# A change to a kernel

A Trainium2 kernel in raw Bass for eight cores. Each change is traced through the code before it is run; then its result is given, and at the end why.

## The inputs

From the reference program:

~~~python
kernel_name = 'mk_hybrid_d1_jaxref_r4_8e6346'
~~~

The reference program's inputs, by name, type and shape, before any split over the cores:

~~~text
L0_attn_a_x: float32 [16, 512, 256]
L0_attn_a_time_maa_x: float32 [1, 1, 256]
L0_attn_a_time_maa_w: float32 [1, 1, 256]
L0_attn_a_time_maa_k: float32 [1, 1, 256]
L0_attn_a_time_maa_v: float32 [1, 1, 256]
L0_attn_a_time_maa_r: float32 [1, 1, 256]
L0_attn_a_maa_w1: float32 [256, 128]
L0_attn_a_maa_w2: float32 [4, 32, 256]
L0_attn_a_decay_w1: float32 [256, 64]
L0_attn_a_decay_w2: float32 [64, 256]
L0_attn_a_time_decay: float32 [1, 1, 256]
L0_attn_a_time_faaaa: float32 [1, 16, 1, 1, 16]
L0_attn_a_Wr: float32 [256, 256]
L0_attn_a_Wk: float32 [256, 256]
L0_attn_a_Wv: float32 [256, 256]
L0_attn_a_Wo: float32 [256, 256]
L0_attn_a_ln_g: float32 [256]
L0_attn_a_ln_b: float32 [256]
L0_attn_b_Wq: float32 [256, 256]
L0_attn_b_Wk: float32 [256, 256]
L0_attn_b_Wv: float32 [256, 256]
L0_attn_b_Wb: float32 [256, 8]
L0_attn_b_ln_w: float32 [256]
L0_attn_b_ln_b: float32 [256]
L0_ffn_router_weight: float32 [16, 256]
L0_ffn_e_bias: float32 [16]
L0_ffn_gate_w: float32 [16, 128, 256]
L0_ffn_up_w: float32 [16, 128, 256]
L0_ffn_down_w: float32 [16, 256, 128]
L0_ffn_sh_gate_w: float32 [256, 256]
L0_ffn_sh_up_w: float32 [256, 256]
L0_ffn_sh_down_w: float32 [256, 256]
~~~

## The kernel

This version passes the check below. Parts that the changes do not touch are left out, as marked.

~~~python
import concourse.bass as bass
from concourse import mybir
from contextlib import ExitStack
CORES, ROWS, T, C = 8, 2, 512, 256
P = 128
NT = T // P
NH = C // P
E, EH = 16, 128
NS = 2
NE = NS + E
SLOTS = 4
RH, RN, RQ = 16, 16, 64
DH, DN, DQ = 8, 32, 32
DB = DQ // 2
DG = T // DQ
EPS = 1e-5
BIG = 1e9
FULL = 2.0 ** 15
XS = FULL / C ** 0.5
ROUTE = 2.5
HS = FULL / (C * ROUTE)
TINY = 1e-30
CONST32 = {"ident": 128, "before": 128, "after": 128, "earlier": RQ, "chunks": 2, "heads8": 8,
# ... lines 24 to 45 stand in the diff
    project.0.2 pairs.0.0 turn.0.1 rank_experts.0 +1 project.0.3 +1 pairs.0.1 turn.0.2 +5 weigh.0 +1 parts.0
    pairs.0.2 turn.0.3 +2 pairs.0.3 +12 invert.0.1.0 +2 invert.0.1.1 invert.0.2.0 invert.0.2.1 +1 invert.0.3.0
    invert.0.3.1 invert.0.4.0 +4 invert.0.4.1 +2 invert.0.5.0 +2 invert.0.5.1 +2 invert.0.6.0 invert.0.6.1
    invert.0.7.0 +2 invert.0.7.1 invert.0.8.0 invert.0.8.1 +3 invert.0.9.0 invert.0.9.1 +1 invert.0.10.0
    invert.0.10.1 invert.0.11.0 invert.0.11.1 +7 invert.0.12.0 invert.0.12.1 invert.0.13.0 invert.0.13.1 +5
    invert.0.14.0 +1 invert.0.14.1 +5 invert.0.15.0 invert.0.15.1 cross.0.0.0 +1 cross.0.0.1 +6 cross.0.1.0
    cross.0.1.1 +4 cross.0.2.0 cross.0.2.1 cross.0.3.0 +1 cross.0.3.1 +4 cross.0.4.0 +1 cross.0.4.1 +1
    cross.0.5.0 +1 cross.0.5.1 +1 cross.0.6.0 +5 cross.0.6.1 +5 cross.0.7.0 cross.0.7.1 +15 ffn_out.0 norm_x2.1
    apply.0.0 apply.0.1 project_in.1 key_state.0.0 project.1.0 query.0.0 update.0.0 project.1.1 key_state.0.1
    query.0.1 update.0.1 turn.1.0 project.1.2 key_state.0.2 query.0.2 pairs.1.0 turn.1.1 update.0.2 project.1.3
    pairs.1.1 key_state.0.3 query.0.3 turn.1.2 update.0.3 key_state.0.4 query.0.4 update.0.4 finish.0.0.0
    pairs.1.2 finish.0.0.1 key_state.0.5 turn.1.3 query.0.5 update.0.5 key_state.0.6 finish.0.0.2 finish.0.0.3
    finish.0.0.4 query.0.6 pairs.1.3 update.0.6 key_state.0.7 query.0.7 update.0.7 key_state.0.8 finish.0.1.0
    query.0.8 update.0.8 finish.0.1.1 finish.0.1.2 key_state.0.9 query.0.9 update.0.9 key_state.0.10 query.0.10
    invert.1.1.0 invert.1.1.1 invert.1.2.0 finish.0.1.3 invert.1.2.1 invert.1.3.0 invert.1.3.1 invert.1.4.0
    update.0.10 invert.1.4.1 invert.1.5.0 invert.1.5.1 invert.1.6.0 key_state.0.11 query.0.11 invert.1.6.1
    invert.1.7.0 invert.1.7.1 finish.0.1.4 invert.1.8.0 invert.1.8.1 invert.1.9.0 invert.1.9.1 invert.1.10.0
    update.0.11 invert.1.10.1 invert.1.11.0 invert.1.11.1 invert.1.12.0 finish.0.2.0 invert.1.12.1
    key_state.0.12 query.0.12 update.0.12 key_state.0.13 invert.1.13.0 finish.0.2.1 invert.1.13.1 finish.0.2.2
    query.0.13 update.0.13 invert.1.14.0 key_state.0.14 query.0.14 finish.0.2.3 invert.1.14.1 invert.1.15.0
    invert.1.15.1 update.0.14 cross.1.0.0 finish.0.2.4 key_state.0.15 query.0.15 cross.1.0.1 cross.1.1.0
    update.0.15 finish.0.3.0 cross.1.1.1 cross.1.2.0 finish.0.3.1 cross.1.2.1 cross.1.3.0 cross.1.3.1
    finish.0.3.2 cross.1.4.0 finish.0.3.3 finish.0.3.4 cross.1.4.1 cross.1.5.0 cross.1.5.1 cross.1.6.0
    cross.1.6.1 cross.1.7.0 ffn_turn.1 route.1 cross.1.7.1 rank_groups.1 +10 rank_experts.1 +1 apply.1.0
    apply.1.1 key_state.1.0 weigh.1 query.1.0 parts.1 update.1.0 +2 key_state.1.1 +1 query.1.1 update.1.1 +5
    key_state.1.2 query.1.2 update.1.2 +2 key_state.1.3 query.1.3 +2 update.1.3 key_state.1.4 query.1.4
    update.1.4 +4 key_state.1.5 query.1.5 update.1.5 finish.1.0.0 finish.1.0.1 +2 finish.1.0.2 +1 finish.1.0.3
    +1 key_state.1.6 +3 query.1.6 +1 update.1.6 +1 key_state.1.7 +2 query.1.7 finish.1.0.4 +1 update.1.7 +1
    finish.1.1.0 +2 key_state.1.8 query.1.8 update.1.8 finish.1.1.1 +1 key_state.1.9 query.1.9 update.1.9 +2
    key_state.1.10 +2 query.1.10 update.1.10 +1 key_state.1.11 +2 finish.1.1.2 finish.1.1.3 query.1.11
    update.1.11 +1 finish.1.1.4 +3 key_state.1.12 +1 finish.1.2.0 +1 finish.1.2.1 query.1.12 update.1.12 +5
    key_state.1.13 query.1.13 update.1.13 +1 finish.1.2.2 finish.1.2.3 +1 key_state.1.14 +5 query.1.14 +2
    finish.1.2.4 update.1.14 +2 key_state.1.15 +1 query.1.15 update.1.15 finish.1.3.0 +1 finish.1.3.1
    finish.1.3.2 +6 finish.1.3.3 finish.1.3.4 +7 ffn_turn.2 +3 route.2 +3 rank_groups.2 +12 rank_experts.2 +3
    ffn_out.1 +5 weigh.2 +2 parts.2 +101 ffn_out.2
"""
def experts_in_order(k):
    for e in range(NE):
        yield from (("g", k, e, 0), ("g", k, e, 1), ("u", k, e, 0), ("u", k, e, 1))
        if e > 0:
            yield from (("d", k, e - 1, 0), ("d", k, e - 1, 1))
    yield from (("d", k, NE - 1, 0), ("d", k, NE - 1, 1))
def ordered(schedule):
    order, items = [], []
    for word in schedule.split():
        if word[0] == "+":
            order += [next(items[0]) for _ in range(int(word[1:]))]
            continue
        name, *numbers = word.split(".")
        numbers = [int(n) for n in numbers]
        if name == "ffn_out":
            order += list(items.pop(0))
        elif name == "ffn_turn":
            items.append(experts_in_order(numbers[0]))
        order.append((name, *numbers))
    return order
ORDER_1, ORDER_2 = ordered(SCHEDULE_1), ordered(SCHEDULE_2)
def follow(order, *stages):
    for step in order:
        for named in stages:
            if step[0] in named:
                named[step[0]](*step[1:])
class Ring:
    def __init__(self, sem, tag, banks, names):
        self.banks, self.turn = banks, {name: n for n, name in enumerate(names)}
        self.filled = sem(f"{tag}_filled")
        self.emptied = [sem(f"{tag}{i}_emptied") for i in range(3)]
    def take(self, pe, name):
        n = self.turn[name]
        if n >= 3:
            pe.wait_ge(self.emptied[n % 3], n // 3)
        return self.banks[n % 3]
    def bank(self, name):
        return self.banks[self.turn[name] % 3]
    def wait_fill(self, eng, name):
        eng.wait_ge(self.filled, self.turn[name] + 1)
        return self.bank(name)
    def empty(self, name):
        return self.emptied[self.turn[name] % 3]
# ... lines 125 to 130 left out
def hybrid_layers(nc, x, maa, maa_w1, maa_w2, decay_w1, decay_w2, time_decay, u_col, w_rkvo, ln_a,
# ... lines 132 to 137 left out
    with ctx:
# ... lines 139 to 210 left out
        class Ffn:
# ... lines 212 to 280 left out
            def pe_down(self, pe, k, e, part):
                self.wait(pe, "lo", k, e + 1)
                if (e, part) == (0, 0) and k > 0:
                    self.wait(pe, "res", k, 0)
                for t in (2 * part, 2 * part + 1):
# ... lines 286 to 290 left out
                if part == 1:
# ... lines 292 to 294 left out
            def on_tensor(self, pe):
                return {"ffn_turn": lambda k: self.pe_turn(pe, k), "route": lambda k: (self.pe_gate_bank(pe, k), self.pe_route(pe, k)),
                        "parts": lambda k: self.pe_parts(pe, k), "g": lambda k, e, a: self.pe_gate(pe, k, e, a),
                        "u": lambda k, e, a: self.pe_up(pe, k, e, a),
                        "d": lambda k, e, part: self.pe_down(pe, k, e, part)}
# ... lines 300 to 310 left out
            def on_sync(self, sp):
                return {"parts": lambda k: self.sp_parts(sp, k),
# ... lines 313 to 341 left out
            def on_scalar(self, act):
                return {"ffn_turn": lambda k: self.act_turn(act, k), "route": lambda k: self.act_route(act, k),
                        "parts": lambda k: self.act_parts(act, k), "g": lambda k, e, a: self.act_gate(act, k, e, a),
                        "d": lambda k, e, part: self.act_hi(act, k, e) if (e, part) == (NE - 1, 0) else None}
# ... lines 346 to 352 left out
            def on_gpsimd(self, pool):
                return {"g": lambda k, e, a: self.lo_step(pool, True, k, e - 1) if e > 0 and a == 0 else None,
                        "d": lambda k, e, part: self.lo_step(pool, True, k, e) if (e, part) == (NE - 1, 0) else None}
# ... lines 356 to 360 left out
            def dve_ranks(self, dve, link, k, values, n, low, ranks_out):
# ... lines 362 to 367 left out
                lo = low.rearrange("p (a b) -> p a b", b=n).unsqueeze(1).to_broadcast([P, NT, n, n])
# ... lines 369 to 412 left out
                        self.wait(dve, self.gated, k, e + 1)
                        self.wait(dve, f"spread{r % SLOTS}", k, 16 * (r // SLOTS + 1))
                        dve.tensor_tensor(th, th, self.spread[r % SLOTS], ALU.mult).then_inc(self.s["wd"], 1)
                    return
                if e < NS:
                    self.wait(dve, self.gated, k, e + 1)
                else:
                    self.wait(dve, "wd", k, e - NS + 1)
                self.wait(dve, "u", k, e + 1)
                if e >= 1 or k > 0:
                    self.wait(dve, "lo", k, e)
                dve.scalar_tensor_tensor(self.h[:, :], UBK[:, :], self.up_factor[:, e:e + 1], th, ALU.mult, ALU.mult).then_inc(self.s["h"], 1)
            def dve_out(self, dve, k):
                xr = X[self.runs[k][0]]
                for n, bank in enumerate((YA, YB)):
                    self.wait(dve, *(("ya", k, 1), ("dn", k, NE))[n])
                    dve.scalar_tensor_tensor(xr[:, 2 * n:2 * n + 2, :], bank[:, :].rearrange("p (t c) -> p t c", c=C),
                                             FO[:, :], xr[:, 2 * n:2 * n + 2, :], ALU.mult, ALU.add).then_inc(self.s["res"], 1)
            def on_vector(self, dve, link):
                return {"ffn_turn": lambda k: self.dve_turn(dve, k),
                        "rank_groups": lambda k: self.dve_rank_groups(dve, link, k),
                        "rank_experts": lambda k: self.dve_rank_experts(dve, link, k),
                        "weigh": lambda k: self.dve_weigh(dve, link, k),
                        "g": lambda k, e, a: self.dve_gate(dve, k, e, a),
                        "u": lambda k, e, a: self.dve_up(dve, k, e, a),
                        "d": lambda k, e, part: self.lo_step(dve, False, k, e) if (e, part) == (NE - 1, 0) else None,
                        "ffn_out": lambda k: self.dve_out(dve, k)}
        with ExitStack() as stack:
            sem = Sems(stack)
            def t(name, shape, dt=f32):
                return sb(name, shape, dt, stack)
            MAA = t("MAA", [P, 5, NH])
            W1, W2 = t("W1", [P, NH, P]), t("W2", [P, C])
            DW1, DWM = t("DW1", [P, NH, 64]), t("DWM", [P, RH])
            UC, UB = t("UC", [P, NH]), t("UB", [P, NH, P])
            WR = t("WR", [P, 4, NH, C])
            LNA = t("LNA", [P, 2, NH])
            GD32, U32 = t("gate_down32", [P, NE * C]), t("up32", [P, NE * C])
            G32, U32v = (w[:, :].rearrange("p (a n) -> p a n", a=NH) for w in (GD32, U32))
            D32 = GD32[:, :].rearrange("p (e n) -> p e n", e=NE)
            wd = WD[:, :, :, :].rearrange("p s e n -> p (s e n)")
            SQ = wd.bitcast(f32).rearrange("p (a n) -> p a n", a=NH)
            SQ16 = wd.bitcast(bf16).rearrange("p (m a n) -> p m a n", m=2, a=NH)
            ONE = t("one", [P, 1], bf16)
            WARM = t("warm", [P, 2])
            N2, RN_, NM = (t(n, [P, 2 * NE]) for n in ("norm2", "rnorm", "norm"))
            MX, MB = t("mx", [2 * NE, 1]), t("mb", [2 * NE, P])
            MS, RS, NN, RR = (t(n, [P, 2 * NE]) for n in ("ms", "rs", "nn", "rr"))
            DM, DX, DSQ, DR = (t(n, [P, 1]) for n in ("dm", "dx", "dsq", "dr"))
            DM2 = t("dm2", [P, NH])
            DXB = t("dxb", [1, P])
            XT, XX = t("xt", [P, NH, T + 1]), t("xx", [P, NH, T])
            TM, DT = t("tm", [P, T]), t("dt", [P, T])
            XF = t("xf", [P, 2, NH, T])
            u32_parts = [U32[:, n * NH * T:(n + 1) * NH * T] for n in range(3)]
            KK, VV = ([t(n, [P, NT, C])[:, :, :], u32_parts[m].rearrange("p (t c) -> p t c", c=C)]
                      for m, n in enumerate(("k", "v")))
            RT = [t("rT", [P, NH, T])[:, :, :], u32_parts[2].rearrange("p (a t) -> p a t", a=NH)]
            WE, DEC, WS = ([t(f"{n}{row}", shape) for row in range(ROWS)] for n, shape in (
                ("we", [P, NT * RH]), ("dec", [P, 2, NT * RH]), ("ws", [P, NH, NT, 2])))
            WX = [N[row][:, :, :].rearrange("p t c -> p (t c)") for row in range(ROWS)]
            KT, PR = t("kT", [P, NH, T]), t("rk", [P, NH, T])
            RX = t("rx", [P, NH, 8, P])
            WM, EW = t("wm", [P, 2, 512]), t("ew", [P, 2, 2, 512])
            KWP = t("kwp", [P, 2, C])
            S = t("s", [P, 2, NH, P])
            SM, Y, YN, YT, DV = t("sm", [P, NH, P]), t("y", [P, C]), t("yn", [P, C]), t("yT", [P, C]), t("dv", [P, C])
            ystats, ymv, yve = (t(n, [P, NT, k]) for n, k in (("yst", 6), ("ymv", 2), ("yve", 2)))
            DW2, TD = YN[0:64, :], YT[0:1, :]
            d_chain, p_zero, d_weights, warm = sem("dve_chain"), sem("pool_cleared"), sem("decay_weights"), sem("warm_tile")
            ld_consts, ld_mix, ld_proj, ld_route = (sem("loaded_" + n) for n in ("consts", "mix", "projections", "router"))
            x_in = [sem(f"x{row}_loaded") for row in range(ROWS)]
            w_in = [sem(n) for n in ("gate_loaded", "up_loaded", "down_loaded")]
            w = sem.group("w", "sq norm root pow turn max rs scaled hi lo dn dsq most dpow dscaled dhi done")
            R = [sem.group(f"r{row}", "xt xx mixin m half mixed dt we wx dec ws k v r kt prod rx0 rx1 wm e p used kw s yv yr yn yt")
                 for row in range(ROWS)]
            norms = Norms(sem, [("x", *s[1:]) if s[0] == "norm_x" else ("y", *s[1:]) for s in ORDER_1
                                if s[0] in ("norm_x", "project_y")])
# ... lines 491 to 497 stand in the diff
                        "intra": [("diag", *n), ("kv", *n)], "inter": [("y", *n)],
                        "turn_y": [("yT", *n)], "project_y": [("o", *n)]}.get(name) or []
            def fills_of(on_second):
                return [name for s in ORDER_1 for name in fills(s) if on_second_ring(s) == on_second]
            def on_second_ring(step):
                return step[1] == 1 and step[0] in ("mix_in", "mix_first", "mix", "use", "decay_rates", "decays")
            first, second = Ring(sem, "ring", banks[5:], fills_of(False)), Ring(sem, "ffn_ring", banks[:3], fills_of(True))
            def early(row):
                return second if row == 1 else first
            late = first
            ffn = Ffn(sem, stack, "fa", [(0, (norms.done[0], 1 + NT), True)],
                      big=(GD32[:, 0:1024].rearrange("p (a t) -> p a t", a=NH),
                           GD32[:, 1024:2048].bitcast(f16).rearrange("p (s a t) -> p s a t", s=2, a=NH),
                           GD32[:, 2048:3072].bitcast(f16).rearrange("p (b s t) -> p b s t", b=2, s=2),
                           GD32[:, 3072:3584], GD32[:, 3584:4096],
                           [GD32[:, 4096:4608]] + [U32[:, 3072 + n * T:3584 + n * T] for n in range(3)]),
                      first_waits=((w["lo"], 4 * NH), (w["done"], 2), (ld_route, 2 * 16)),
                      before_route={0: lambda pe: second.wait_empty(pe)})
            with nc.Block() as block:
                @block.sync
                def _(sp):
                    sp.dma_start(X[0][:, :, :], x_rows[0]).then_inc(x_in[0], 16)
                    sp.dma_start(CC32[:, :], c32).then_inc(ld_consts, 16)
                    for dst, src in ((MAA[:, :, :], maa.rearrange("p (f a) -> p f a", a=NH)),
                                     (W1[:, :, :], maa_w1.rearrange("(a p) n -> p a n", p=P)),
                                     (W2[:, :], maa_w2.rearrange("f k n -> (f k) n")),
                                     (DW1[:, :, :], decay_w1.rearrange("(a p) n -> p a n", p=P)),
                                     (DW2, decay_w2), (TD, time_decay.unsqueeze(0)), (UC[:, :], u_col)):
                        sp.dma_start(dst, src).then_inc(ld_mix, 16)
                    for dst, src in ((WR[:, :, :, :], w_rkvo.rearrange("f (a p) n -> p f a n", p=P)),
                                     (LNA[:, :, :], ln_a.rearrange("p (f a) -> p f a", a=NH)),
                                     (CC16[:, :], c16)):
                        sp.dma_start(dst, src).then_inc(ld_proj, 16)
                    sp.dma_start(G32, gate.rearrange("(a p) n -> p a n", p=P)).then_inc(w_in[0], 16)
                    sp.dma_start(U32v, up.rearrange("(a p) n -> p a n", p=P)).then_inc(w_in[1], 16)
                    sp.dma_start(X[1][:, :, :], x_rows[1]).then_inc(x_in[1], 16)
                    sp.dma_start(WRT[:, :, :], router.rearrange("(a p) n -> p a n", p=P)).then_inc(ld_route, 16)
                    sp.dma_start(EB[:, :], e_bias.unsqueeze(0).to_broadcast([P, E])).then_inc(ld_route, 16)
                    sp.wait_ge(w["hi"], NH)
                    sp.wait_ge(w["lo"], 2 * NH)
                    sp.dma_start(D32, down.rearrange("e p n -> p e n")).then_inc(w_in[2], 16)
                    follow(ORDER_1, ffn.on_sync(sp))
                @block.tensor
                def _(pe):
                    def norms_sum(m):
                        pe.wait_ge(p_zero, 1)
                        pe.wait_ge(w["sq"], NH * (m + 1))
                        for e in range(NE):
                            for a in range(NH):
                                last = pe.matmul(YA[:, m * NE + e:m * NE + e + 1], SQ16[:, m, a, e * EH:e * EH + EH],
                                                 ONE[:, :], start=a == 0, stop=a == NH - 1)
                        last.then_inc(w["norm"], 1)
                    def norms_turn():
                        pe.wait_ge(ld_consts, 16)
                        pe.wait_ge(w["turn"], 1)
                        pe.transpose(YA[0:2 * NE, P:2 * P], NM[:, :], ident[:, :]).then_inc(w["norm"], 1)
                    def norms_max():
                        pe.wait_ge(w["max"], 1)
                        pe.matmul(YA[:, 2 * P:2 * P + 2 * NE], MB[:, :], ident[0:2 * NE, 0:2 * NE], start=True, stop=True)\
                          .then_inc(w["norm"], 1)
                    def down_turn():
                        pe.wait_ge(w["turn"], 2)
                        pe.transpose(YB[0:1, 0:P], DM[:, :], ident[:, :]).then_inc(w["norm"], 1)
                    def down_max():
                        pe.wait_ge(w["max"], 2)
                        pe.matmul(YB[:, P:P + 1], DXB[:, :], ident[0:1, 0:1], start=True, stop=True).then_inc(w["norm"], 1)
                    def mix_in(row):
                        pe.wait_ge(ld_consts, 16)
                        pe.wait_ge(norms.done[row], 1)
                        for a in range(NH):
                            b = early(row).take(pe, ("x", row, a))
                            for i in range(NT):
                                last = pe.transpose(b[:, i * P:i * P + P], N[row][:, i, a * P:a * P + P], ident[:, :])
                            last.then_inc(early(row).filled, 1)
                    def mix_first(row):
                        b = early(row).take(pe, ("m", row))
                        pe.wait_ge(ld_mix, 7 * 16)
                        for a in range(NH):
                            pe.wait_ge(R[row]["mixin"], a + 1)
# ... lines 577 to 587 stand in the diff
                        ring, xf = early(row), XF[:, f % 2, :, :]
                        if f == 0:
                            b = ring.take(pe, (row, "dt"))
                            for a in range(NH):
                                last = pe.matmul(b[0:64, :], DW1[:, a, :], xf[:, a, :], start=a == 0, stop=a == NH - 1)
                            last.then_inc(ring.filled, 1)
                        elif f < 3:
                            for n in range(2):
                                b = ring.take(pe, (row, f"{'_kv'[f]}{n}"))
                                for j in range(2):
                                    i = 2 * n + j
                                    for a in range(NH):
                                        last = pe.matmul(b[:, j * C:j * C + C], xf[:, a, i * P:i * P + P],
                                                         WR[:, f, a, :], start=a == 0, stop=a == NH - 1)
                                last.then_inc(ring.filled, 1)
                        else:
                            for n in range(NH):
                                b = ring.take(pe, (row, f"r{n}"))
                                for a in range(NH):
                                    last = pe.matmul(b[:, :], WR[:, 0, a, n * P:n * P + P], xf[:, a, :],
                                                     start=a == 0, stop=a == NH - 1)
                                last.then_inc(ring.filled, 1)
                    def decay_rates(row):
                        b = early(row).take(pe, ("w", row))
                        pe.wait_ge(d_weights, 1)
                        pe.wait_ge(R[row]["dt"], 1)
                        for i in range(NT):
                            last = pe.matmul(b[:, i * RH:i * RH + RH], DT[:, i * P:i * P + P], DWM[:, :],
                                             start=True, stop=True)
                        last.then_inc(early(row).filled, 1)
                    def decays(row):
                        b = early(row).take(pe, ("dec", row))
                        pe.wait_ge(R[row]["we"], 1)
                        pe.matmul(b[:, 0:64], K32["before"][:, :], WE[row][:, :], start=True, stop=True)
                        pe.matmul(b[:, 64:128], K32["after"][:, :], WE[row][:, :], start=True, stop=True)
                        pe.wait_ge(R[row]["wx"], 1)
                        for i in range(NT):
                            for a in range(NH):
                                rates = WX[row][:, i * C + a * P:i * C + a * P + P]
                                at = 128 + a * 8 + 2 * i
                                last = pe.matmul(b[:, at:at + 2], rates, K32["chunks"][:, :], start=True, stop=True)
                        last.then_inc(early(row).filled, 1)
                    def prep(row):
                        pe.wait_ge(R[row]["k"], 2)
                        for a in range(NH):
                            b = late.take(pe, ("kT", row, a))
                            for i in range(NT):
                                last = pe.transpose(b[:, i * P:i * P + P], KK[row][:, i, a * P:a * P + P], ident[:, :])
                            last.then_inc(late.filled, 1)
                    def args(row, i):
                        for n in range(2):
                            b = late.take(pe, ("arg", row, i, n))
                            pe.matmul(b[:, :], identb[:, :], K16["forbid"][:, :], start=True, stop=False)
                            pe.wait_ge(R[row]["wm"], 2 * i + n + 1)
                            pe.matmul(b[:, :], K32["after"][:, :], WM[:, n, :], start=False, stop=True)\
                              .then_inc(late.filled, 1)
                    def scores(row, i):
                        pe.wait_ge(R[row]["kt"], 2)
                        pe.wait_ge(R[row]["rx0"], i + 1)
                        pe.wait_ge(R[row]["rx1"], i + 1)
                        for a in range(NH):
                            b = late.take(pe, ("score", row, i, a))
                            for c in range(2):
                                at = i * P + c * RQ
                                last = pe.matmul(b[c * RQ:c * RQ + RQ, :], KT[:, a, at:at + RQ],
                                                 RX[:, a, :, c * RQ:c * RQ + RQ], start=True, stop=True)
                            last.then_inc(late.filled, 1)
                    def carried(row, i, c):
                        b, at = late.bank(("y", row, i)), i * P + c * RQ
                        pe.wait_ge(R[row]["s"], 2 * i + c + 1)
                        for a in range(NH):
                            last = pe.matmul(b[c * RQ:c * RQ + RQ, C + a * P:C + a * P + P],
                                             RT[row][:, a, at:at + RQ], S[:, c, a, :], start=True, stop=True)
                        return last
                    def intra(row, i):
                        b = late.take(pe, ("diag", row, i))
                        pe.wait_ge(d_weights, 1)
                        pe.wait_ge(R[row]["prod"], 1)
                        for a in range(NH):
                            last = pe.matmul(b[:, a * P:a * P + P], PR[:, a, i * P:i * P + P], UB[:, a, :],
                                             start=True, stop=True)
                        last.then_inc(late.filled, 1)
                        b = late.take(pe, ("kv", row, i))
# ... lines 671 to 677 left out
                        last.then_inc(late.filled, 1)
                        b = late.take(pe, ("y", row, i))
                        pe.wait_ge(R[row]["p"], 2 * i + 2)
                        for h in range(RH):
                            for c in range(2):
                                rows = slice(c * RQ, c * RQ + RQ)
# ... lines 684 to 687 left out
                    def inter(row, i):
                        carried(row, i, 1).then_inc(late.filled, 1)
                    def turn_y(row, i):
                        b = late.take(pe, ("yT", row, i))
# ... lines 692 to 694 left out
                        last.then_inc(late.filled, 1)
                    def project_y(row, i):
                        b = late.take(pe, ("o", row, i))
# ... lines 698 to 701 left out
                        last.then_inc(late.filled, 1)
                    stages = dict(norms_sum=norms_sum, norms_turn=norms_turn, norms_max=norms_max, down_turn=down_turn,
                                  down_max=down_max, mix_in=mix_in, mix_first=mix_first, mix=mix, use=use,
                                  decay_rates=decay_rates, decays=decays, prep=prep, args=args, scores=scores,
                                  intra=intra, inter=inter, turn_y=turn_y, project_y=project_y)
                    follow(ORDER_1, ffn.on_tensor(pe), stages)
                @block.scalar
                def _(act):
                    def squares(m):
# ... lines 711 to 713 left out
                    def high(m, a):
# ... lines 715 to 722 left out
                    def down_square():
                        act.wait_ge(w["dn"], 2)
                        act.activation(SQ[:, :, :].rearrange("p a n -> p (a n)"), GD32[:, :], ACT.Square).then_inc(w["dsq"], 1)
                    def down_parts(n):
                        half = slice(NE // 2 * n, NE // 2 * (n + 1))
                        act.wait_ge(w["dscaled"], 1)
                        act.copy(WD[:, 0, half, :], D32[:, half, :]).then_inc(w["dhi"], 1)
                    def mix_in(row):
# ... lines 731 to 737 left out
                    def mix_first(row):
                        b = early(row).wait_fill(act, ("m", row))
                        act.activation(TM[:, :], b[:, :], ACT.Tanh).then_inc(R[row]["m"], 1)
                        act.wait_ge(R[row]["m"], 1)
                        act.sem_inc(early(row).empty(("m", row)), 1)
                    def use(row, f):
# ... lines 744 to 765 left out
                    def decay_rates(row):
# ... lines 767 to 770 left out
                    def decays(row):
# ... lines 772 to 778 left out
                    def prep(row):
# ... lines 780 to 786 left out
                    def args(row, i):
# ... lines 788 to 805 left out
                    def spread_first(row):
# ... lines 807 to 809 left out
                    def spread_next(row, i):
                        spread(row, i + 1)
                    def turn_y(row, i):
# ... lines 813 to 818 left out
                    stages = dict(squares=squares, high=high, down_square=down_square, down_parts=down_parts,
                                  mix_in=mix_in, mix_first=mix_first, use=use, decay_rates=decay_rates, decays=decays,
                                  prep=prep, args=args, spread_first=spread_first, spread_next=spread_next, turn_y=turn_y)
# ... lines 822 to 826 left out
                def _(dve):
                    link = linker(dve, d_chain)
                    def norms_root():
# ... lines 830 to 832 left out
                    def norms_turn():
# ... lines 834 to 838 left out
                    def norms_max():
# ... lines 840 to 842 left out
                    def factors():
# ... lines 844 to 853 left out
                    def down_norms(n):
                        half = slice(NE // 2 * n, NE // 2 * (n + 1))
# ... lines 856 to 858 left out
                    def down_most(a):
                        dve.wait_ge(w["dsq"], 1)
                        dve.tensor_reduce(DM2[:, a:a + 1], SQ[:, a, :], AX.X, ALU.max).then_inc(w["most"], 1)
                    def down_turn():
                        dve.wait_ge(w["most"], NH)
                        dve.tensor_reduce(DM[:, :], DM2[:, :], AX.X, ALU.max).then_inc(w["turn"], 1)
                    def down_max():
# ... lines 866 to 869 left out
                    def down_root():
                        dve.wait_ge(w["norm"], 6)
                        dve.tensor_copy(DSQ[:, :], YB[:, P:P + 1]).then_inc(w["root"], 1)
                    def down_scale():
# ... lines 874 to 878 left out
                    def down_parts(n):
                        half = slice(NE // 2 * n, NE // 2 * (n + 1))
                        dve.wait_ge(w["dhi"], n + 1)
                        dve.tensor_tensor(WD[:, 1, half, :], D32[:, half, :], WD[:, 0, half, :], ALU.subtract).then_inc(w["done"], 1)
                    def decay_weights():
# ... lines 884 to 895 left out
                    def norm_x(row):
# ... lines 897 to 899 left out
                    def mix_in(row):
# ... lines 901 to 911 left out
                    def mix(row, f):
# ... lines 913 to 915 left out
                        for a in range(NH):
                            b = ring.wait_fill(dve, ("mix", row, f, a))
# ... lines 918 to 920 left out
                            dve.sem_inc(ring.empty(("mix", row, f, a)), 1)
                        xf = XF[:, f % 2, :, :]
                        dve.tensor_tensor(xf, xf, XT[:, :, 1:T + 1], ALU.add).then_inc(R[row]["mixed"], 1)
                    def decay_rates(row):
# ... lines 925 to 927 left out
                    def prep(row):
# ... lines 929 to 932 left out
                    def scores(row, i):
# ... lines 934 to 940 left out
                    def intra(row, i):
# ... lines 942 to 963 left out
                    def inter(row, i):
# ... lines 965 to 975 left out
                    def norm_y(row, i):
# ... lines 977 to 984 left out
                    def project_y(row, i):
# ... lines 986 to 989 left out
                    def norm_x1(row, i):
                        norms.standardise(dve, row, (i, i + 1), ("y", row, i))
                    stages = dict(norms_root=norms_root, norms_turn=norms_turn, norms_max=norms_max,
                                  factors=factors, down_norms=down_norms, down_most=down_most, down_turn=down_turn,
                                  down_max=down_max, down_root=down_root, down_scale=down_scale, down_parts=down_parts,
                                  decay_weights=decay_weights, norm_x=norm_x, mix_in=mix_in, mix=mix,
                                  decay_rates=decay_rates, prep=prep, scores=scores, intra=intra, inter=inter,
                                  norm_y=norm_y, project_y=project_y, norm_x1=norm_x1)
                    follow(ORDER_1, ffn.on_vector(dve, link), stages)
                @block.gpsimd
                def _(pool):
                    def norms_root():
# ... lines 1002 to 1006 left out
                    def low(m, a, n):
                        half = slice(NE // 2 * EH * n, NE // 2 * EH * (n + 1))
# ... lines 1009 to 1012 left out
                    def down_root():
                        pool.wait_ge(w["root"], 2)
                        pool.tensor_tensor(DR[:, :], DSQ[:, :], K32["nhalf"][:, 0:1], ALU.pow).then_inc(w["dpow"], 1)
                    def norm_x(row):
# ... lines 1017 to 1035 left out
                    def decayed(row, i):
# ... lines 1037 to 1043 left out
                        for c in range(2):
                            rows = slice(c * RQ, c * RQ + RQ)
# ... lines 1046 to 1051 left out
                    def rates_first(row):
                        pool.wait_ge(R[row]["we"], 1)
                        rates(row, 0)
                    def spread_first(row):
                        pool.wait_ge(R[row]["r"], 2)
                        spread(row, 0)
                    def decayed_first(row):
# ... lines 1059 to 1061 left out
                    def products(row):
# ... lines 1063 to 1067 left out
                    def scores(row, i):
                        if i < NT - 1:
                            rates(row, i + 1)
                    def spread_next(row, i):
                        spread(row, i + 1)
                    def inter(row, i):
# ... lines 1074 to 1076 left out
                    def turn_y(row, i):
                        if i < NT - 1:
                            decayed(row, i + 1)
                    def project_y(row, i):
# ... lines 1081 to 1087 left out
                    stages = dict(norms_root=norms_root, low=low, down_root=down_root, norm_x=norm_x,
                                  rates_first=rates_first, spread_first=spread_first, decayed_first=decayed_first,
                                  products=products, scores=scores, spread_next=spread_next, inter=inter, turn_y=turn_y, project_y=project_y)
                    follow(ORDER_1, ffn.on_gpsimd(pool), stages)
            sem.end()
        with ExitStack() as stack:
# ... lines 1094 to 1134 left out
            def early(row):
                return second if row == 1 else first
# ... lines 1137 to 1145 left out
            with nc.Block() as block:
                @block.sync
                def _(sp):
# ... lines 1149 to 1164 left out
                    def cross(row, part, step):
                        if (part, step) != (7, 1):
# ... lines 1167 to 1175 left out
                    def ffn_out(k):
# ... lines 1177 to 1180 left out
                    follow(ORDER_2, ffn.on_sync(sp), dict(pairs=pairs, cross=cross, ffn_out=ffn_out))
                    sp.wait_ge(stored, 2 * ROWS * 16)
                @block.tensor
                def _(pe):
                    def project_in(row):
# ... lines 1186 to 1188 left out
                        for a in range(NH):
                            b = early(row).take(pe, ("x", row, a))
                            for i in range(NT):
                                last = pe.transpose(b[:, i * P:i * P + P], N[row][:, i, a * P:a * P + P], ident[:, :])
                            last.then_inc(early(row).filled, 1)
                    def project(row, i):
                        pe.wait_ge(ld_delta, 3 * 16)
                        pe.wait_ge(D[row]["xt"], 2)
                        b = early(row).take(pe, ("kv", row, i))
                        for a in range(NH):
                            last = pe.matmul(b[:, :], XT[:, a, i * P:i * P + P], WKV[:, a, :], start=a == 0, stop=a == NH - 1)
                        last.then_inc(early(row).filled, 1)
                        b = early(row).take(pe, ("qb", row, i))
# ... lines 1202 to 1204 left out
                        last.then_inc(early(row).filled, 1)
                    def turn(row, i):
                        pe.wait_ge(D[row]["kh"], i + 1)
                        b = early(row).take(pe, ("t1", row, i))
# ... lines 1209 to 1211 left out
                        last.then_inc(early(row).filled, 1)
                        b = early(row).take(pe, ("t2", row, i))
# ... lines 1214 to 1216 left out
                        last.then_inc(early(row).filled, 1)
                    def pairs(row, i):
# ... lines 1219 to 1221 left out
                        b = early(row).take(pe, ("ap", row, i))
                        for at, left, right in ((0, KBT[row], KX), (C, KHT[row], QX)):
                            for a in range(NH):
                                for c in range(4):
                                    rows, toks = slice(32 * c, 32 * c + 32), slice(i * P + 32 * c, i * P + 32 * c + 32)
                                    last = pe.matmul(b[rows, at + a * P:at + a * P + P], left[:, a, toks], right[:, a, :, rows],
                                                     start=True, stop=True)
                        last.then_inc(early(row).filled, 1)
                    def apply(row, n):
# ... lines 1231 to 1237 left out
                        for name, xs in (("wk", KB), ("wv", VB)):
                            b = late.take(pe, (name, row, n))
# ... lines 1240 to 1245 left out
                            last.then_inc(late.filled, 1)
# ... lines 1247 to 1252 left out
                    def key_state(row, g):
                        rows, toks = slice(32 * (g % 4), 32 * (g % 4) + 32), slice(g * 32, g * 32 + 32)
# ... lines 1255 to 1299 left out
                def _(act):
# ... lines 1301 to 1320 left out
                    def turn(row, i):
                        b = early(row).wait_fill(act, ("t1", row, i))
                        toks = slice(i * P, i * P + P)
# ... lines 1324 to 1329 left out
                        for h in range(4):
                            rows = slice(DN * h, DN * h + DN)
# ... lines 1332 to 1345 left out
                    def apply(row, n):
                        b = late.wait_fill(act, ("wk", row, n))
                        for j in range(2):
                            toks = slice((2 * n + j) * P, (2 * n + j) * P + P)
# ... lines 1350 to 1353 left out
                    def key_state(row, g):
                        c = g % 4
                        rows = slice(32 * c, 32 * c + 32)
# ... lines 1357 to 1370 left out
                def _(dve):
# ... lines 1372 to 1401 left out
                    def invert(row, r, step):
# ... lines 1403 to 1409 left out
                        for b in range(2):
                            at, tmp = slice(DB * b, DB * b + r), TMP_IN[:, b, 0:r, 0:r]
# ... lines 1412 to 1417 left out
                    def cross(row, part, step):
                        n = DB + part
# ... lines 1420 to 1423 left out
                        q = 4 * (part % 4)
                        if part < 4:
# ... lines 1426 to 1442 left out
                    def apply(row, n):
# ... lines 1444 to 1448 left out
                        for j in range(2):
                            toks = slice((2 * n + j) * P, (2 * n + j) * P + P)
# ... lines 1451 to 1460 left out
                    def finish(row, i, part):
                        o = O[row][:, i, :]
                        if part == 0:
# ... lines 1464 to 1467 left out
                        elif part == 1:
# ... lines 1469 to 1472 left out
                        elif part == 2:
                            link(dve.tensor_tensor(o, o, LNB[:, 1, :], ALU.add))
                            link(dve.tensor_tensor(X[row][:, i, :], o, X[row][:, i, :], ALU.add))
                        elif part == 3:
# ... lines 1477 to 1483 left out
                def _(pool):
# ... lines 1485 to 1501 left out
                    def turn(row, i):
# ... lines 1503 to 1505 left out
                        toks = slice(i * P, i * P + P)
# ... lines 1507 to 1515 left out
                    def finish(row, i, part):
                        if part == 0:
# ... lines 1518 to 1520 left out
                        elif part == 3:
# ... lines 1522 to 1554 left out
def kernel(**inputs):
# ... lines 1556 to 1583 left out
    args, feeds = [], [{} for _ in range(CORES)]
    for name, a in arrays.items():
        a = np.ascontiguousarray(a)
        parts = np.split(a, CORES) if name == "x" else [a] * CORES
        for feed, part in zip(feeds, parts):
            feed[f"in_{name}"] = part
        args.append(nc.dram_tensor(f"in_{name}", parts[0].shape, mybir.dt.from_np(a.dtype), kind="ExternalInput").ap())
    out = nc.dram_tensor("out", (ROWS, T, C), mybir.dt.float32, kind="ExternalOutput").ap()
    hybrid_layers(nc, *args, out)
    r = run(nc, feeds, core_ids=list(range(CORES)))
    return np.concatenate([core["out"] for core in r.results], 0)
~~~

## The check

Each version is built for the chip and then run in the instruction-level simulator with its race detector on. The run must end, and the outputs must be finite and agree with the reference within bounds. A version can fail by a data race, a semaphore race, a deadlock, NaN or inf, wrong values, a read of memory that it has not written, or a refusal by the build. The simulator fills memory that was never written with NaN and refuses most reads of bytes that still belong to an earlier tile.

## Change 1, to the kernel above

~~~diff
--- before.py
+++ after.py
@@ -24,22 +24,22 @@
            "same16": 128, "same32": 128, "heads4": 4, "causal": DQ, "nhalf": 32}
 CONST16 = {"identb": 128, "forbid": 512, "group_low": 16, "expert_low": 256}
 SCHEDULE_1 = """
-    norm_x.0 decay_weights mix_in.0 mix_first.0 mix.0.0 squares.0 use.0.0 mix.0.1 norms_sum.0 squares.1 use.0.1
-    mix.0.2 decay_rates.0 norm_x.1 rates_first.0 use.0.2 norms_sum.1 norms_root mix.0.3 use.0.3 norms_turn norms_max
-    factors decays.0 high.0.0 mix_in.1 prep.0 spread_first.0 decayed_first.0 products.0 high.0.1 args.0.0 low.0.0.0 low.0.0.1 mix_first.1 scores.0.0
-    spread_next.0.0 mix.1.0 intra.0.0 low.0.1.0 inter.0.0 norm_y.0.0 args.0.1 low.0.1.1 scores.0.1 turn_y.0.0
-    use.1.0 spread_next.0.1 project_y.0.0 mix.1.1 high.1.0 high.1.1 low.1.0.0 low.1.0.1 intra.0.1
-    norm_x1.0.0 inter.0.1 norm_y.0.1 args.0.2 scores.0.2 low.1.1.0 low.1.1.1 turn_y.0.1 spread_next.0.2
-    down_norms.0 project_y.0.1 use.1.1 down_norms.1 decay_rates.1 mix.1.2 intra.0.2 norm_x1.0.1 inter.0.2
-    norm_y.0.2 args.0.3 scores.0.3 turn_y.0.2 project_y.0.2 intra.0.3 norm_x1.0.2 down_square down_most.0
-    use.1.2 down_most.1 down_turn down_max down_root inter.0.3 down_scale norm_y.0.3 decays.1 mix.1.3
-    rates_first.1 turn_y.0.3 project_y.0.3 down_parts.0 norm_x1.0.3 down_parts.1 use.1.3 prep.1 args.1.0
-    ffn_turn.0 route.0 +1 spread_first.1 rank_groups.0 +3 scores.1.0 +2 decayed_first.1 products.1
-    rank_experts.0 +2 weigh.0 intra.1.0 +2 spread_next.1.0 +2 parts.0 inter.1.0 norm_y.1.0 args.1.1 +3
-    scores.1.1 turn_y.1.0 +6 spread_next.1.1 project_y.1.0 intra.1.1 norm_x1.1.0 +1 inter.1.1 norm_y.1.1 +2
-    args.1.2 +1 scores.1.2 turn_y.1.1 +2 project_y.1.1 intra.1.2 norm_x1.1.1 +1 spread_next.1.2 inter.1.2
-    norm_y.1.2 args.1.3 +3 scores.1.3 turn_y.1.2 +2 project_y.1.2 intra.1.3 norm_x1.1.2 inter.1.3 +2 norm_y.1.3
-    +4 turn_y.1.3 +2 project_y.1.3 +35 norm_x1.1.3 +32 ffn_out.0
+    norm_x.0 decay_weights mix_in.0 mix_first.0 mix.0.0 mix.0.1 squares.0 use.0.0 norms_sum.0 squares.1 use.0.1
+    mix.0.2 mix.0.3 decay_rates.0 norm_x.1 rates_first.0 use.0.2 norms_sum.1 norms_root use.0.3 norms_turn norms_max
+    factors decays.0 high.0.0 mix_in.1 prep.0 spread_first.0 decayed_first.0 products.0 high.0.1 args.0.0 low.0.0.0
+    low.0.0.1 mix_first.1 scores.0.0 spread_next.0.0 mix.1.0 mix.1.1 intra.0.0 low.0.1.0 inter.0.0 norm_y.0.0
+    args.0.1 low.0.1.1 scores.0.1 turn_y.0.0 use.1.0 spread_next.0.1 project_y.0.0 high.1.0 high.1.1 low.1.0.0
+    low.1.0.1 intra.0.1 norm_x1.0.0 inter.0.1 norm_y.0.1 args.0.2 scores.0.2 low.1.1.0 low.1.1.1 turn_y.0.1
+    spread_next.0.2 down_norms.0 project_y.0.1 use.1.1 down_norms.1 decay_rates.1 mix.1.2 mix.1.3 intra.0.2
+    norm_x1.0.1 inter.0.2 norm_y.0.2 args.0.3 scores.0.3 turn_y.0.2 project_y.0.2 intra.0.3 norm_x1.0.2 down_square
+    down_most.0 use.1.2 down_most.1 down_turn down_max down_root inter.0.3 down_scale norm_y.0.3 decays.1
+    rates_first.1 turn_y.0.3 project_y.0.3 down_parts.0 norm_x1.0.3 down_parts.1 use.1.3 prep.1 args.1.0 ffn_turn.0
+    route.0 +1 spread_first.1 rank_groups.0 +3 scores.1.0 +2 decayed_first.1 products.1 rank_experts.0 +2 weigh.0
+    intra.1.0 +2 spread_next.1.0 +2 parts.0 inter.1.0 norm_y.1.0 args.1.1 +3 scores.1.1 turn_y.1.0 +6
+    spread_next.1.1 project_y.1.0 intra.1.1 norm_x1.1.0 +1 inter.1.1 norm_y.1.1 +2 args.1.2 +1 scores.1.2 turn_y.1.1
+    +2 project_y.1.1 intra.1.2 norm_x1.1.1 +1 spread_next.1.2 inter.1.2 norm_y.1.2 args.1.3 +3 scores.1.3 turn_y.1.2
+    +2 project_y.1.2 intra.1.3 norm_x1.1.2 inter.1.3 +2 norm_y.1.3 +4 turn_y.1.3 +2 project_y.1.3 +35 norm_x1.1.3
+    +32 ffn_out.0
 """
 SCHEDULE_2 = """
     norm_x2.0 ffn_turn.0 route.0 rank_groups.0 project_in.0 +2 project.0.0 project.0.1 +2 turn.0.0
@@ -491,7 +491,7 @@
             def fills(step):
                 name, n = step[0], step[1:]
                 return {"mix_in": [("x", *n, 0), ("x", *n, 1)], "mix_first": [("m", *n)],
-                        "mix": [("mix", *n, 0), ("mix", *n, 1)],
+                        "mix": [("mix", n[0], n[1] + k, a) for a in range(NH) for k in range(2)] if len(n) == 2 and n[1] % 2 == 0 else [],
                         "use": [(n[0], fill) for fill in (("dt",), ("k0", "k1"), ("v0", "v1"), ("r0", "r1"))[n[-1] % 4]] if n else [],
                         "decay_rates": [("w", *n)], "decays": [("dec", *n)], "prep": [("kT", *n, 0), ("kT", *n, 1)],
                         "args": [("arg", *n, 0), ("arg", *n, 1)], "scores": [("score", *n, 0), ("score", *n, 1)],
@@ -577,11 +577,15 @@
                             last = pe.matmul(b[:, :], W1[:, a, :], XF[:, 1, a, :], start=a == 0, stop=a == NH - 1)
                         last.then_inc(early(row).filled, 1)
                     def mix(row, f):
+                        if f % 2:
+                            return
                         pe.wait_ge(R[row]["m"], 1)
-                        part = slice(32 * f, 32 * f + 32)
-                        for a in range(NH):
-                            pe.matmul(early(row).take(pe, ("mix", row, f, a))[:, :], W2[part, a * P:a * P + P], TM[part, :],
-                                      start=True, stop=True, tile_position=(32 * f, 0)).then_inc(early(row).filled, 1)
+                        for a in range(NH):
+                            for g in (f, f + 1):
+                                part = slice(32 * g, 32 * g + 32)
+                                pe.matmul(early(row).take(pe, ("mix", row, g, a))[:, :], W2[part, a * P:a * P + P],
+                                          TM[part, :], start=True, stop=True, tile_position=(32 * g, 0))\
+                                  .then_inc(early(row).filled, 1)
                     def use(row, f):
                         pe.wait_ge(R[row]["mixed"], f + 1)
                         pe.wait_ge(ld_proj, 3 * 16)
~~~

### Trace

1. The diff, hunk by hunk.
   - `SCHEDULE_1`: `mix.r.1` moves to directly after `mix.r.0`, and `mix.r.3` to directly after `mix.r.2`, for rows 0 and 1. The other tokens are re-wrapped. This sets the program order on every engine and the numbering of the two 3-bank rings.
   - `fills`: an even `mix` now names four fills, in the order (f,a0), (f+1,a0), (f,a1), (f+1,a1). An odd one names none.
   - PE `mix`: an odd f returns at once. An even f issues four matmuls into ring banks, with `tile_position=(32 * g, 0)`, reading `W2` and `TM`.

2. Schedule tokens. Is a step lost, or a `+n` count altered? Row 0 keeps `use.0.0 … use.0.3`, `decay_rates.0`, the norm steps and `decays.0` in their old relative order. Row 1 keeps `use.1.0`, `use.1.1 down_norms.1 decay_rates.1`, `use.1.2`, `decays.1` and `use.1.3`. The tail from `ffn_turn.0` has the same words and counts (+1, +3, +2, +2, +2, +2, +3, +6 and so on to +35, +32). Only the four odd mixes moved.

3. The `fills` expression. The dictionary is built for every step, so could the new entry raise an error on a step with short numbers? It is `[...] if len(n) == 2 and n[1] % 2 == 0 else []`. The condition is evaluated first, so `norm_x.0` (one number), `decay_weights` (none) and `("g", k, e, a)` (three) give `[]`. A two-number step such as `spread_next.0.0` builds a list that is then discarded by the lookup. An odd mix gives `[]`. Each row still has 2 × 4 = 8 mix fills, so ring totals are unchanged, including whatever `wait_empty` counts.

4. Numbering against issue order. `fills` iterates a outside and k inside; PE iterates `for a in range(NH)` outside and `for g in (f, f + 1)` inside. Row 0 on `first`: x a0=0, x a1=1, m=2, (0,a0)=3, (1,a0)=4, (0,a1)=5, (1,a1)=6, dt=7, k0=8, k1=9, (2,a0)=10, (3,a0)=11, (2,a1)=12, (3,a1)=13, w=14, v0=15, v1=16, r0=17, r1=18. PE takes them in this order, so `filled` reaches turn+1 exactly when that fill has completed. The matmuls are in different row tiles; could a later one complete first? The Trainium skill's TensorE page says MATMULs start and end in program order, row tiles included, so the count stays meaningful.

5. Does the out-of-order draining deadlock? DVE `mix` drains `for a in range(NH)` at one f: it empties 3, then 5 (`mix.0.0`), then 4, then 6 (`mix.0.1`).
   - Fills 3, 4, 5 go to slots 0, 1, 2. Their waits are `emptied[0] >= 1`, `emptied[1] >= 1`, `emptied[2] >= 1`, met by x0, x1 and m.
   - Fill 6 goes to slot 0 and waits `emptied[0] >= 2`, which is fill 3 drained, the first thing DVE does.
   - DVE waits for fill 5 by `filled >= 6`, which does not need fill 6.
   - dt=7 goes to slot 1 and waits for fill 4, the first drain of `mix.0.1`. DVE runs `mix.0.1` immediately after `mix.0.0`, before anything that needs dt.

6. Second pair, row 0. Fill 10 (slot 1) needs 7 drained by ACT `use.0.0`; 11 needs k0=8 and 12 needs k1=9, drained by `use.0.1`, which precedes `mix.0.2` in the schedule. Fill 13 needs 10, which `mix.0.2` drains first. Then w=14 needs 11, the first drain of `mix.0.3`, and DVE has `mix.0.3` before `decay_rates.0`. v0=15 needs 12 and v1=16 needs 13, both drained by then. No cycle.

7. Row 1 on `second`, banks 0 to 2. Call the fills after m n..n+3 for `mix.1.0`, dt=n+4, k0=n+5, k1=n+6, w=n+7, then n+8..n+11 for `mix.1.2`, v0=n+12. Fill n+10 shares a bank with w; DVE and the schedule have `decay_rates.1` before `mix.1.2`, so w can be drained. n+11 needs n+8, the first drain of the pair. v0 needs n+9, the first drain of `mix.1.3`, which precedes `use.1.2`. Interleaved row 0 steps such as `intra.0.0` follow the pair on both PE and DVE, and neither matmul needs them.

8. Semaphore identity. Can an increment of `emptied[j]` stand for a different drain? Fill m+3 is issued only after fill m was drained, so the increments on one slot occur one fill at a time, whichever engine makes them. Draining 5 before 4 touches two different semaphores. The waits remain unambiguous.

9. PSUM collision. Two row tiles now run back to back. The PSUM page says TensorE writes from different row tiles into one bank collide. (0,a0), (1,a0), (0,a1) go to slots 0, 1, 2, three different banks. The fourth returns to slot 0 only after the DVE drain of the first. DVE reading slot 2 beside that write is a different bank. The lines by which the drain waits before `dve.sem_inc(ring.empty(...))` are left out, and untouched.

10. `XF` reuse. DVE `mix` writes `XF[:, f % 2]`, and now two mixes precede `use.r.0`. f=0 and f=1 use different halves, so `use.r.0` still finds its data: `mixed >= f + 1`, with DVE still in f order. `mix.0.2` overwrites half 0, read by `use.0.0`; `mix.0.3` overwrites half 1, read by `use.0.1`. The lines at the head of DVE `mix` are left out, but both fills of the pair are issued by PE after `use.0.1`. PE completes matmuls in order, so `wait_fill` on fill 10 or 11 already implies both readers ended. The same holds in row 1, where `use.1.1` precedes `mix.1.2`.

11. Half 1 before `mix.r.1`. PE `mix_first` reads `XF[:, 1, a, :]`. `mix.r.1` now comes sooner, yet fill (1,a0) follows `mix_first` on PE and also waits `R[row]["m"]`, produced by Tanh of that result. Across rows, `mix.1.0` and `mix.1.1` fills follow `use.0.2` and `use.0.3` on PE. `TM` for row 1 is written by ACT after fill ("m", 1), which PE issues after all row 0 mixes. That closes.

12. Operands. `W2[part, a*P:a*P+P]` and `TM[part, :]` start at partition 32g, matching `tile_position=(32 * g, 0)` for g = 0..3; the output is one whole bank of 512 fp32. All are legal and the same slices as before, with g in place of f. `pe.wait_ge(R[row]["m"], 1)` now stands once per pair, ahead of all four matmuls, so none lacks it.

13. Weighing. No fault was found. The riskiest access is the fourth fill of a pair, which returns to the bank of the first while DVE drains out of ring order; `pe.wait_ge(self.emptied[n % 3], n // 3)` orders it, and DVE drains that bank first. The second risk, overwriting `XF` half 1 in `mix.r.3`, is closed by PE order after `use.r.1`. The forecast is a pass, with small doubt left for the omitted DVE lines.

Verdict before the run: it passes the check (chance of passing: 94 in 100).

### Result

The version passed the check. It also gave the right result on a Trainium2 chip.

## Why change 1 passed

A near version deadlocked:

~~~text
DeadlockException: Deadlock detected!
simulate(): machine quiescent with 24 timeline(s) still parked — deadlock:
  core 0 I-1577: parked on SemWait { wait: SyncWait { sync_type: semaphore, id: 190, ant_name: Some("ring_filled"), wait_mode: sem_ge_imm, wait_value: Some(15), wait_reg: None }, receive_overhead_ns: 8 }
  core 0 I-195: parked on SemWait { wait: SyncWait { sync_type: semaphore, id: 193, ant_name: Some("ring2_emptied"), wait_mode: sem_ge_imm, wait_value: Some(4), wait_reg: None }, receive_overhead_ns: 12 }
[cut]
~~~

From that version to this one:

~~~diff
--- before.py
+++ after.py
@@ -25,20 +25,20 @@
 CONST16 = {"identb": 128, "forbid": 512, "group_low": 16, "expert_low": 256}
 SCHEDULE_1 = """
-    norm_x.0 decay_weights mix_in.0 mix_first.0 mix.0.0 squares.0 use.0.0 mix.0.1 norms_sum.0 squares.1 use.0.1
-    mix.0.2 decay_rates.0 norm_x.1 rates_first.0 use.0.2 norms_sum.1 norms_root mix.0.3 use.0.3 norms_turn norms_max
-    factors decays.0 high.0.0 mix_in.1 prep.0 spread_first.0 decayed_first.0 products.0 high.0.1 args.0.0 low.0.0.0 low.0.0.1 mix_first.1 scores.0.0
-    spread_next.0.0 mix.1.0 intra.0.0 low.0.1.0 inter.0.0 norm_y.0.0 args.0.1 low.0.1.1 scores.0.1 turn_y.0.0
-    use.1.0 spread_next.0.1 project_y.0.0 mix.1.1 high.1.0 high.1.1 low.1.0.0 low.1.0.1 intra.0.1
-    norm_x1.0.0 inter.0.1 norm_y.0.1 args.0.2 scores.0.2 low.1.1.0 low.1.1.1 turn_y.0.1 spread_next.0.2
-    down_norms.0 project_y.0.1 use.1.1 down_norms.1 decay_rates.1 mix.1.2 intra.0.2 norm_x1.0.1 inter.0.2
-    norm_y.0.2 args.0.3 scores.0.3 turn_y.0.2 project_y.0.2 intra.0.3 norm_x1.0.2 down_square down_most.0
-    use.1.2 down_most.1 down_turn down_max down_root inter.0.3 down_scale norm_y.0.3 decays.1 mix.1.3
-    rates_first.1 turn_y.0.3 project_y.0.3 down_parts.0 norm_x1.0.3 down_parts.1 use.1.3 prep.1 args.1.0
-    ffn_turn.0 route.0 +1 spread_first.1 rank_groups.0 +3 scores.1.0 +2 decayed_first.1 products.1
-    rank_experts.0 +2 weigh.0 intra.1.0 +2 spread_next.1.0 +2 parts.0 inter.1.0 norm_y.1.0 args.1.1 +3
-    scores.1.1 turn_y.1.0 +6 spread_next.1.1 project_y.1.0 intra.1.1 norm_x1.1.0 +1 inter.1.1 norm_y.1.1 +2
-    args.1.2 +1 scores.1.2 turn_y.1.1 +2 project_y.1.1 intra.1.2 norm_x1.1.1 +1 spread_next.1.2 inter.1.2
-    norm_y.1.2 args.1.3 +3 scores.1.3 turn_y.1.2 +2 project_y.1.2 intra.1.3 norm_x1.1.2 inter.1.3 +2 norm_y.1.3
-    +4 turn_y.1.3 +2 project_y.1.3 +35 norm_x1.1.3 +32 ffn_out.0
+    norm_x.0 decay_weights mix_in.0 mix_first.0 mix.0.0 mix.0.1 squares.0 use.0.0 norms_sum.0 squares.1 use.0.1
+    mix.0.2 mix.0.3 decay_rates.0 norm_x.1 rates_first.0 use.0.2 norms_sum.1 norms_root use.0.3 norms_turn norms_max
+    factors decays.0 high.0.0 mix_in.1 prep.0 spread_first.0 decayed_first.0 products.0 high.0.1 args.0.0 low.0.0.0
+    low.0.0.1 mix_first.1 scores.0.0 spread_next.0.0 mix.1.0 mix.1.1 intra.0.0 low.0.1.0 inter.0.0 norm_y.0.0
+    args.0.1 low.0.1.1 scores.0.1 turn_y.0.0 use.1.0 spread_next.0.1 project_y.0.0 high.1.0 high.1.1 low.1.0.0
+    low.1.0.1 intra.0.1 norm_x1.0.0 inter.0.1 norm_y.0.1 args.0.2 scores.0.2 low.1.1.0 low.1.1.1 turn_y.0.1
+    spread_next.0.2 down_norms.0 project_y.0.1 use.1.1 down_norms.1 decay_rates.1 mix.1.2 mix.1.3 intra.0.2
+    norm_x1.0.1 inter.0.2 norm_y.0.2 args.0.3 scores.0.3 turn_y.0.2 project_y.0.2 intra.0.3 norm_x1.0.2 down_square
+    down_most.0 use.1.2 down_most.1 down_turn down_max down_root inter.0.3 down_scale norm_y.0.3 decays.1
+    rates_first.1 turn_y.0.3 project_y.0.3 down_parts.0 norm_x1.0.3 down_parts.1 use.1.3 prep.1 args.1.0 ffn_turn.0
+    route.0 +1 spread_first.1 rank_groups.0 +3 scores.1.0 +2 decayed_first.1 products.1 rank_experts.0 +2 weigh.0
+    intra.1.0 +2 spread_next.1.0 +2 parts.0 inter.1.0 norm_y.1.0 args.1.1 +3 scores.1.1 turn_y.1.0 +6
+    spread_next.1.1 project_y.1.0 intra.1.1 norm_x1.1.0 +1 inter.1.1 norm_y.1.1 +2 args.1.2 +1 scores.1.2 turn_y.1.1
+    +2 project_y.1.1 intra.1.2 norm_x1.1.1 +1 spread_next.1.2 inter.1.2 norm_y.1.2 args.1.3 +3 scores.1.3 turn_y.1.2
+    +2 project_y.1.2 intra.1.3 norm_x1.1.2 inter.1.3 +2 norm_y.1.3 +4 turn_y.1.3 +2 project_y.1.3 +35 norm_x1.1.3
+    +32 ffn_out.0
 """
 SCHEDULE_2 = """
~~~

The riskiest point is the pairing itself. PE now issues (f,a0), (f+1,a0), (f,a1), (f+1,a1) together, but DVE drains f+1 only in the later `mix` step. On a three-bank ring, no step on which DVE depends may need a new fill before that drain.

The near version kept `mix.0.2 decay_rates.0 norm_x.1 ... mix.0.3`. Recounted, row 0 gives (2,a0)=10, (3,a0)=11, (2,a1)=12, (3,a1)=13, w=14. PE's `take` for w is `pe.wait_ge(self.emptied[n % 3], n // 3)`, that is slot 2 at 4: the message's `ring2_emptied` with `wait_value: Some(4)`. It needs fill 11 drained, which DVE does in `mix.0.3`. The consumer of w waits for 14 + 1 = 15, the message's `ring_filled` value. DVE runs `decay_rates.0` before `mix.0.3`, so each waits for the other. The message names no engine, and the bodies of `decay_rates` on ACT and DVE are left out, so whether the parked `ring_filled` wait is DVE's own, or ACT's with DVE behind it, is not shown.

The line `mix.0.2 mix.0.3 decay_rates.0` breaks the cycle by draining 11 first. The rule comes from the code's ring. Row 1's adjacent pairs prevent a like cycle on `second`; the near version stopped in row 0, so that one was not seen to fail.

The trace in hindsight. The forecast was right, and step 6 decided it: "w=14 needs 11, the first drain of `mix.0.3`, and DVE has `mix.0.3` before `decay_rates.0`". The near version's two waits, 15 and 4, match that numbering. Step 13 ranks fill 6's type of return as riskiest; that bank is drained first by the same `mix`, while w=14 is the fill that actually parked in the near version. Steps 9 and 10 rested on left-out DVE `mix` lines, and the draining of dt, k and w in steps 6 and 7 on left-out `use` and `decay_rates` lines. The pass, with the correct chip result, settles the doubt about deadlock in both rows for this code.

To carry over. When fills of a later step are issued early into a small ring, number them and check, for each following fill, that the step draining the bank it needs comes before any step of the same engine that depends on that fill.
